# A change to a kernel

A Trainium2 kernel in Tile for eight cores. Each change is traced through the code before it is run; then its result is given, and at the end why.

## The inputs

From the reference program:

~~~python
kernel_name = 'mk_decoder_preln_d1_seqx_r4_3567b8'
~~~

The reference program's inputs, by name, type and shape, before any split over the cores:

~~~text
x: bfloat16 [64, 256, 256]
ctx_1024: bfloat16 [64, 120, 256]
L0_attn_W: bfloat16 [768, 256]
L0_attn_b: bfloat16 [768]
L0_xattn_Wq: bfloat16 [256, 256]
L0_xattn_Wkv: bfloat16 [32, 256]
L0_xattn_Wc: bfloat16 [256, 256]
L0_ffn_W_router: bfloat16 [256, 4]
L0_ffn_W1: bfloat16 [4, 256, 1024]
L0_ffn_b1: bfloat16 [4, 1024]
L0_ffn_Wo: bfloat16 [1024, 256]
L0_ffn_bo: bfloat16 [256]
L0_ffn_ln_gamma: bfloat16 [256]
L0_ffn_ln_beta: bfloat16 [256]
~~~

## The kernel

This version passes the check below. Parts that the changes do not touch are left out, as marked.

~~~python
from concourse import bass, mybir
from concourse.masks import make_identity
from concourse.kernels.custom_comms.mesh import tile_mesh_allgather_device
BF = mybir.dt.bfloat16
F32 = mybir.dt.float32
ALU = mybir.AluOpType
ACTF = mybir.ActivationFunctionType
AX = mybir.AxisListType
GROUPS = [list(range(8))]
NB = 8
M = 120
SCALE = 0.25
NEG = -1.0e30
SORTED = (4, 2, 2)
FIRST = [sum(SORTED[:g]) for g in range(3)]
GROUP = [g for g, n in enumerate(SORTED) for _ in range(n)]
TILES = [n * 2 + 3 for n in SORTED]
CAP = [n * 256 for n in SORTED]
I32 = mybir.dt.int32
U32 = mybir.dt.uint32
LIMIT_SELF = 3600.0 / 540
LIMIT_CROSS = 3600.0 * 16 / 270
def input_shard_spec():
    return {}
class Consts:
    pass
def load_consts(tc, nc, ins, cp, wp):
    c = Consts()
    c.ident = cp.tile([128, 128], BF, name="ident")
    make_identity(nc, c.ident[:])
    raw = [wp.tile([128, 2, 1024], BF, tag=f"raw{i}", name=f"raw{i}") for i in range(2)]
# ... lines 32 to 34 left out
    brow = wp.tile([1, 512], BF, name="brow")
# ... lines 36 to 44 left out
    c.wr = cp.tile([128, 2, 4], BF, name="wr")
    c.rows = raw[1][0:1, 1280:1792].rearrange("p (a c) -> p a c", c=256)
    c.bo = cp.tile([1, 256], BF, name="bo")
    c.wo = cp.tile([128, 8, 256], BF, name="wo")
    c.ones = cp.tile([128, 256], BF, name="ones")
    nc.vector.memset(c.ones[:], 1.0)
    c.kz = [cp.tile([128, 2, 8, 256], BF, name=f"kz{i}") for i in range(3)]
    nc.vector.memset(c.kz[0][:], 0.0)
    c.prio = cp.tile([128, 2, 4], F32, name="prio")
    for e in range(4):
        nc.gpsimd.memset(c.prio[:, :, e:e + 1], float(4 - e))
    c.mhalf = cp.tile([128, 2], F32, name="mhalf")
    nc.gpsimd.memset(c.mhalf[:], -0.5)
    c.eps = cp.tile([128, 2], F32, name="eps")
    nc.gpsimd.memset(c.eps[:, 0:1], 1e-5)
    nc.gpsimd.memset(c.eps[:, 1:2], 0.0)
    c.wkeo = cp.tile([128, 2, 2, 4, 32], BF, name="wkeo")
    nc.gpsimd.memset(c.wkeo[:], 0.0)
    return c
def load_late(nc, ins, c):
    nc.sync.dma_start(out=c.wr[:], in_=ins["L0_ffn_W_router"][:, :].rearrange("(k p) e -> p k e", p=128))
    nc.sync.dma_start(out=c.rows[:, 0, :], in_=ins["L0_ffn_ln_gamma"][:].unsqueeze(0))
    nc.sync.dma_start(out=c.rows[:, 1, :], in_=ins["L0_ffn_ln_beta"][:].unsqueeze(0))
    nc.sync.dma_start(out=c.bo[0:1, :], in_=ins["L0_ffn_bo"][:].unsqueeze(0))
    nc.sync.dma_start(out=c.wo[:], in_=ins["L0_ffn_Wo"][:, :].rearrange("(i p) o -> p i o", p=128))
def transposed_weight(nc, ps, c, dst, src, lo, hi, act=False):
    for i in range(lo, hi):
        pt = ps.tile([128, 2, 128], BF, tag="mm", name="wt_ps")
        for k in range(2):
            nc.tensor.transpose(pt[:, k, :], src[:, i, k * 128:(k + 1) * 128], c.ident[:])
        if act and i % 2:
            nc.scalar.copy(out=dst[:, :, i * 128:(i + 1) * 128], in_=pt[:])
        else:
            nc.vector.tensor_copy(out=dst[:, :, i * 128:(i + 1) * 128], in_=pt[:])
def prep_biases(nc, cp, ps, c):
    c.wT = cp.tile([128, 2, 768], BF, name="wT")
    c.bqv = cp.tile([128, 2], F32, name="bqv")
    pt = ps.tile([128, 2, 1], F32, tag="mm", name="bq_ps")
    for i in range(2):
        nc.tensor.matmul(pt[:, i, :], lhsT=c.brow[:, i * 128:(i + 1) * 128], rhs=c.ones[0:1, 0:1], start=True, stop=True)
    nc.vector.tensor_copy(out=c.bqv[:], in_=pt[:, :, 0])
    c.bvb = cp.tile([128, 2, 256], F32, name="bvb")
    pb = ps.tile([128, 2, 256], F32, tag="mm", name="bv_ps")
    for j in range(2):
        nc.tensor.matmul(pb[:, j, :], lhsT=c.ones[0:1, 0:128], rhs=c.brow[:, 256:512], start=True, stop=True)
    nc.vector.tensor_copy(out=c.bvb[:], in_=pb[:])
def prep_xattn_weights(nc, cp, ps, c):
    c.wqT = cp.tile([128, 2, 256], BF, name="wqT")
    transposed_weight(nc, ps, c, c.wqT, c.wq_raw, 0, 2)
    c.wcT = cp.tile([128, 2, 256], BF, name="wcT")
    transposed_weight(nc, ps, c, c.wcT, c.wc_raw, 0, 2)
    c.wkvT = cp.tile([128, 2, 32], BF, name="wkvT")
    pt = ps.tile([128, 2, 32], BF, tag="mm", name="wkvt_ps")
# ... lines 98 to 104 left out
def prep_late(nc, cp, ps, c):
    c.gb = cp.tile([128, 2, 256], F32, name="gb")
    gps = ps.tile([128, 2, 256], F32, tag="mm", name="gb_ps")
    nc.tensor.matmul(gps[:], lhsT=c.ones[0:1, 0:128], rhs=c.rows, start=True, stop=True)
    nc.vector.tensor_copy(out=c.gb[:], in_=gps[:])
    c.bob = cp.tile([128, 256], F32, name="bob")
    bps = ps.tile([128, 256], F32, tag="mm", name="bo_ps")
    nc.tensor.matmul(bps[:], lhsT=c.ones[0:1, 0:128], rhs=c.bo[:], start=True, stop=True)
    nc.vector.tensor_copy(out=c.bob[:], in_=bps[:])
def ln_stats(nc, wk, x, tag):
    st = wk.tile([128, 2, 6], F32, tag=tag + "st", name="ln_st")
    mv = wk.tile([128, 2, 2], F32, tag=tag + "mv", name="ln_mv")
    for j in range(2):
        nc.vector.bn_stats(out=st[:, j, :], in_=x[:, j, :])
        nc.vector.bn_aggr(out=mv[:, j, :], in_=st[:, j, :])
    return mv
def rstd_act(nc, wk, c, mv, tag, ret=False):
    r = wk.tile([128, 2], F32, tag=tag + "rs", name="rs")
    nc.scalar.activation(out=r[:], in_=mv[:, :, 1], func=ACTF.Ln, bias=c.eps[:, 0:1])
    last = nc.scalar.activation(out=r[:], in_=r[:], func=ACTF.Exp, scale=-0.5)
    return (r, last) if ret else r
def rstd_pool(nc, wk, c, mv, eps, tag):
    r = wk.tile([128, 2], F32, tag=tag + "rs", name="rs")
    nc.vector.tensor_scalar(out=r[:], in0=mv[:, :, 1], scalar1=eps, scalar2=None, op0=ALU.add)
    nc.gpsimd.tensor_tensor(out=r[:], in0=r[:], in1=c.mhalf[:], op=ALU.pow)
    return r
def ln_apply(eng, x, mv, r, out):
    for j in range(2):
        eng.tensor_scalar(out=out[:, j, :], in0=x[:, j, :], scalar1=mv[:, j, 0:1], scalar2=r[:, j:j + 1],
                          op0=ALU.subtract, op1=ALU.mult)
def transpose_tokens(nc, wk, ps, c, src, tag, bufs=None):
    pt = ps.tile([128, 2, 256], BF, tag="mm", name="tt_ps")
    for j in range(2):
        for k in range(2):
            nc.tensor.transpose(pt[:, k, j * 128:(j + 1) * 128], src[:, j, k * 128:(k + 1) * 128], c.ident[:])
    dst = wk.tile([128, 2, 256], BF, tag=tag, name=tag, bufs=bufs)
    nc.vector.tensor_copy(out=dst[:], in_=pt[:])
    return dst
def normalize_half(nc, wk, pv, out):
    r = wk.tile([128, 2, 8, 1], F32, tag="nh_r", name="nh_r")
    nc.vector.reciprocal(out=r[:], in_=pv[:, :, :, 16:17])
    nc.vector.tensor_tensor(out=out.rearrange("p j (h d) -> p j h d", h=8), in0=pv[:, :, :, 0:16],
                            in1=r[:].to_broadcast([128, 2, 8, 16]), op=ALU.mult)
class Phase1:
    def __init__(self, nc, wk, pst, ps, c, xin, cin, x1, x2, st):
        self.nc, self.wk, self.pst, self.ps, self.c = nc, wk, pst, ps, c
        self.xin, self.cin, self.x1, self.x2, self.st = xin, cin, x1, x2, st
        self.d = [{} for _ in range(NB)]
        self.steps = []
    def at(self, slot, prio, fn, *a):
        self.steps.append((slot, prio, len(self.steps), fn, a))
    def plan(self):
        for b in range(NB):
            t = 12 * b
            if b > 0:
                offs = (1, 2, 3, 4, 5, 6, 8) if b == 1 else (t - 20, t - 19, t - 15, t - 14, t - 12, t - 10, t - 9)
                fns = (self.p_stats, self.p_rstd, self.p_apply, self.p_trans, self.p_q, self.p_k, self.p_v)
                for o, fn in zip(offs, fns):
                    self.at(o, 5, fn, b)
            for m in range(2):
                for i in range(4):
                    s0 = t + 6 * m + i
                    self.at(s0 - 1, 0, self.a_s, b, m, i)
                    self.at(s0, 1, self.a_exp, b, m, i)
                    self.at(s0 + (2.5 if i == 3 else 2), 2, self.a_pv, b, m, i)
                self.at(t + 6 * m + 6, 3, self.a_norm, b, m)
            u = t + 12
            self.at(t + 7, 6, self.ctx_kvt, b)
            self.at(t + 10, 6, self.ctx_mk, b)
            o = (1, 2, 2.5, 3, 4, 5, 6.5) if b == NB - 1 else (1, 2, 3, 4.5, 5.5, 6.5, 9)
            self.at(u + o[0], 4, self.b_stats, b)
            self.at(u + o[1], 4, self.b_rstd, b)
# ... lines 177 to 180 left out
            self.at(u + o[6], 3, self.b_count, b)
            s1, sm, w = (8, 2, u + 13) if b == NB - 1 else (10, 6, u + 20)
            for m in range(2):
                for i in range(2):
# ... lines 185 to 187 left out
                    self.at(s0 + 1, 2, self.l_pv, b, m, i)
                self.at(u + s1 + sm * m + (2 if sm == 2 else 3), 3, self.l_norm, b, m)
            if b == NB - 1:
                o = (0, 1, 1.3, 1.6, 1.9, 2.5, 3.6, 4.6)
            else:
                o = (0, 1, 2, 3, 4) + ((5.5, 7.5, 9) if b == NB - 2 else (8, 10, 12))
            fns = (self.o_trans, self.o_proj, self.r_stats, self.r_rstd, self.r_apply, self.r_trans, self.r_logits,
                   self.r_place)
            for k, fn in enumerate(fns):
                self.at(w + o[k], 4 if k < 6 else 9, fn, b)
    def run(self):
        for _, _, _, fn, a in sorted(self.steps, key=lambda e: e[:3]):
            fn(*a)
    def p_stats(self, b):
        self.d[b]["mv"] = ln_stats(self.nc, self.wk, self.xin[b], "a")
    def p_rstd(self, b):
        self.d[b]["r"] = rstd_act(self.nc, self.wk, self.c, self.d[b]["mv"], "a")
    def p_apply(self, b):
        d = self.d[b]
        d["xn"] = self.wk.tile([128, 2, 256], BF, tag="xna", name="xna", bufs=2)
        ln_apply(self.nc.vector, self.xin[b], d["mv"], d["r"], d["xn"])
    def p_trans(self, b):
        d = self.d[b]
        d["xnT"] = transpose_tokens(self.nc, self.wk, self.ps, self.c, d["xn"], "xnTa", 2)
    def p_q(self, b):
        self.p_qk(b, 0)
    def p_k(self, b):
        self.p_qk(b, 1)
    def p_qk(self, b, which):
        nc, c, d = self.nc, self.c, self.d[b]
        xnT = d["xnT"]
        pq = self.ps.tile([128, 2, 256], F32, tag="mm", name="pq")
# ... lines 220 to 224 left out
        if which == 0:
            d["q"] = self.wk.tile([128, 2, 256], BF, tag="qT", name="qT")
            nc.vector.tensor_tensor(out=d["q"][:], in0=pq[:], in1=c.bqv[:].unsqueeze(2).to_broadcast([128, 2, 256]),
                                    op=ALU.add)
        else:
            kz = d["kz"] = c.kz[b % 3]
            kT = self.wk.tile([128, 2, 256], BF, tag="kT", name="kT", bufs=2)
            nc.vector.tensor_copy(out=kT[:], in_=pq[:])
            for h in range(8):
                eng = nc.scalar if b == 0 and h % 2 else nc.sync
                eng.dma_start(out=kz[16 * h:16 * h + 16, :, h, :], in_=kT[16 * h:16 * h + 16, :, :])
    def p_v(self, b):
        nc, c, d = self.nc, self.c, self.d[b]
        xnT = d["xnT"]
        v = d["v"] = self.wk.tile([128, 2, 16, 17], BF, tag="v", name="v")
        nc.gpsimd.memset(v[:, :, :, 16:17], 1.0)
        pvv = self.ps.tile([128, 2, 256], F32, tag="mm", name="pvv")
        for s in range(2):
            for k in range(2):
                nc.tensor.matmul(pvv[:, s, :], lhsT=xnT[:, k, s * 128:(s + 1) * 128], rhs=c.wT[:, k, 512:768],
                                 start=(k == 0), stop=(k == 1))
        nc.vector.tensor_tensor(out=v[:, :, :, 0:16], in0=pvv[:].rearrange("p s (h d) -> p s h d", h=16),
                                in1=c.bvb[:].rearrange("p s (h d) -> p s h d", h=16), op=ALU.add)
    def a_s(self, b, m, i):
        nc, d = self.nc, self.d[b]
        kz, q = d["kz"], d["q"]
        sp = d["sp", m, i] = self.ps.tile([128, 2, 512], F32, tag="S", name="sp")
        for e in range(2):
            h = i * 2 + e
            nc.tensor.matmul(sp[:, e, 128:384], lhsT=kz[:, m, h, 0:128], rhs=q[:, m, 0:256], start=True, stop=True)
            nc.tensor.matmul(sp[:, e, 0:128], lhsT=kz[:, m, h, 128:256], rhs=q[:, m, 128:256], start=True, stop=True)
    def a_exp(self, b, m, i):
        nc, d = self.nc, self.d[b]
        sp = d.pop(("sp", m, i))
        pT = d["pT", m, i] = self.wk.tile([128, 2, 3, 128], BF, tag="pT", name="pT", bufs=5)
        nc.scalar.activation(out=pT[:].rearrange("p h b t -> p h (b t)"), in_=sp[:, :, 0:384], func=ACTF.Exp,
                             scale=SCALE)
        nc.gpsimd.affine_select(out=pT[:, :, 0:2, :], in_=pT[:, :, 0:2, :], pattern=[[0, 2], [0, 2], [1, 128]],
                                compare_op=ALU.is_ge, fill=0.0, base=0, channel_multiplier=-1)
    def a_pv(self, b, m, i):
        nc, d = self.nc, self.d[b]
        if i == 0:
            d["pva"] = self.ps.tile([128, 2, 8, 17], F32, tag="pv", name="pva")
        pv, v = d["pva"], d["v"]
        pT = d.pop(("pT", m, i))
        for gi in range(2):
            hl = i * 2 + gi
            h = m * 8 + hl
            nc.tensor.matmul(pv[:, 0, hl, :], lhsT=pT[:, gi, 1, :], rhs=v[:, 0, h, :], start=True, stop=True)
            nc.tensor.matmul(pv[:, 1, hl, :], lhsT=pT[:, gi, 2, :], rhs=v[:, 0, h, :], start=True, stop=False)
            nc.tensor.matmul(pv[:, 1, hl, :], lhsT=pT[:, gi, 0, :], rhs=v[:, 1, h, :], start=False, stop=True)
    def a_norm(self, b, m):
        nc, d = self.nc, self.d[b]
        at = self.wk.tile([128, 2, 128], F32, tag="at", name="at", bufs=2)
        normalize_half(nc, self.wk, d["pva"], at[:])
        if m == 0:
            self.x1[b] = self.wk.tile([128, 2, 256], F32, tag="x1", name="x1", bufs=4)
        cs = slice(m * 128, m * 128 + 128)
        nc.gpsimd.tensor_tensor(out=self.x1[b][:, :, cs], in0=at[:], in1=self.xin[b][:, :, cs], op=ALU.add)
    def ctx_kvt(self, b):
        nc, c, d, ctx = self.nc, self.c, self.d[b], self.cin[:, b, :]
        pt = self.ps.tile([128, 2, M], BF, tag="mm", name="ct_ps")
        for k in range(2):
            nc.tensor.transpose(pt[:, k, :], ctx[:, k * 128:(k + 1) * 128], c.ident[0:M, 0:M])
        d["kvT"] = self.wk.tile([128, 2, M], BF, tag="kvT", name="kvT")
        nc.vector.tensor_copy(out=d["kvT"][:], in_=pt[:])
    def ctx_mk(self, b):
        nc, c, d = self.nc, self.c, self.d[b]
        kvT = d["kvT"]
        mk = d["mk"] = self.wk.tile([128, 2, M], BF, tag="mk", name="mk")
        pm = self.ps.tile([128, 2 * M + 16], F32, tag="mm", name="mk_ps")
# ... lines 296 to 304 left out
        d["vx"] = self.wk.tile([M, 17], F32, tag="vx", name="vx")
        nc.gpsimd.memset(d["vx"][:, 16:17], 1.0)
        nc.vector.tensor_copy(out=d["vx"][:, 0:16], in_=pm[0:M, 2 * M:2 * M + 16])
    def b_stats(self, b):
        self.d[b]["mv"] = ln_stats(self.nc, self.wk, self.x1[b], "b")
    def b_rstd(self, b):
        self.d[b]["r"] = rstd_act(self.nc, self.wk, self.c, self.d[b]["mv"], "b")
    def b_apply(self, b):
        d = self.d[b]
        d["xn"] = self.wk.tile([128, 2, 256], BF, tag="xnb", name="xnb", bufs=2)
        ln_apply(self.nc.vector, self.x1[b], d["mv"], d["r"], d["xn"])
    def b_trans(self, b):
        d = self.d[b]
        d["xnT"] = transpose_tokens(self.nc, self.wk, self.ps, self.c, d["xn"], "xnTb")
    def b_q(self, b):
        nc, c, d = self.nc, self.c, self.d[b]
        xnT = d["xnT"]
        pq = self.ps.tile([128, 2, 256], F32, tag="mm", name="pq2")
        for m in range(2):
            for k in range(2):
                nc.tensor.matmul(pq[:, m, :], lhsT=c.wqT[:, k, m * 128:(m + 1) * 128], rhs=xnT[:, k, :],
                                 start=(k == 0), stop=(k == 1))
        d["qT"] = self.wk.tile([128, 2, 256], BF, tag="qT2", name="qT2")
        nc.scalar.copy(out=d["qT"][:], in_=pq[:])
    def b_pick(self, b):
        nc, wk, d = self.nc, self.wk, self.d[b]
        qT, kvT = d["qT"], d["kvT"]
        sc = self.ps.tile([128, 2, M], F32, tag="mm", name="sc")
# ... lines 333 to 336 left out
        mx = wk.tile([128, 2, 1], F32, tag="xmx", name="xmx")
        nc.vector.reduce_max(out=mx[:], in_=sc[:], axis=AX.X)
        oh = d["oh"] = wk.tile([128, 2, M], BF, tag="xoh", name="xoh")
        nc.vector.tensor_tensor(out=oh[:], in0=sc[:], in1=mx[:].to_broadcast([128, 2, M]), op=ALU.is_equal)
        nm = wk.tile([128, 2, 1], F32, tag="xnm", name="xnm")
        nc.vector.reduce_sum(out=nm[:], in_=oh[:], axis=AX.X)
        nrb = d["nrb"] = wk.tile([128, 2, 1], BF, tag="xnrb", name="xnrb")
        with nc.allow_low_precision(reason="1/ties is a reciprocal of a small integer"):
            nc.vector.reciprocal(out=nrb[:], in_=nm[:])
    def b_count(self, b):
        nc, d = self.nc, self.d[b]
        cn = self.ps.tile([M, 1], F32, tag="mm", name="cn")
        for j in range(2):
            nc.tensor.matmul(cn[:], lhsT=d["oh"][:, j, :], rhs=d["nrb"][:, j, :], start=(j == 0), stop=(j == 1))
        d["vc"] = self.wk.tile([M, 17], BF, tag="vc", name="vc")
        nc.vector.tensor_scalar(out=d["vc"][:], in0=d["vx"][:], scalar1=cn[:], scalar2=None, op0=ALU.mult)
    def l_s(self, b, m, i):
        nc, d = self.nc, self.d[b]
        sp = d["lp", m, i] = self.ps.tile([M, 2, 2, 256], F32, tag="S", name="lp")
        for eo in range(2):
            for gi in range(2):
                rows = slice(32 * (i * 2 + gi), 32 * (i * 2 + gi) + 32)
                nc.tensor.matmul(sp[:, gi, eo, :], lhsT=d["mk"][rows, eo, :], rhs=d["qT"][rows, m, :], start=True,
                                 stop=True)
    def l_exp(self, b, m, i):
        nc, d = self.nc, self.d[b]
        sp = d.pop(("lp", m, i))
        pT = d["pX", m, i] = self.wk.tile([M, 4, 256], BF, tag="pX", name="pX")
        self.last = nc.scalar.activation(out=pT[:].rearrange("p h t -> p (h t)"), in_=sp[:].rearrange("p a b t -> p (a b t)"),
                             func=ACTF.Exp, scale=SCALE)
    def l_pv(self, b, m, i):
        nc, d = self.nc, self.d[b]
        if i == 0:
            d["pvb"] = self.ps.tile([128, 2, 8, 17], F32, tag="pv", name="pvb")
        pT = d.pop(("pX", m, i))
        for hh in range(4):
            for j in range(2):
                nc.tensor.matmul(d["pvb"][:, j, i * 4 + hh, :], lhsT=pT[:, hh, j * 128:(j + 1) * 128], rhs=d["vc"][:],
                                 start=True, stop=True)
    def l_norm(self, b, m):
        d = self.d[b]
        if m == 0:
            d["ao"] = self.wk.tile([128, 2, 256], BF, tag="ao", name="ao", bufs=2)
        normalize_half(self.nc, self.wk, d["pvb"], d["ao"][:, :, m * 128:m * 128 + 128])
    def o_trans(self, b):
        d = self.d[b]
        d["aoT"] = transpose_tokens(self.nc, self.wk, self.ps, self.c, d["ao"], "aoT", 2)
    def o_proj(self, b):
        nc, c, d = self.nc, self.c, self.d[b]
        py = self.ps.tile([128, 2, 256], F32, tag="mm", name="py")
        for j in range(2):
            for k in range(2):
                nc.tensor.matmul(py[:, j, :], lhsT=d["aoT"][:, k, j * 128:(j + 1) * 128], rhs=c.wcT[:, k, :],
                                 start=(k == 0), stop=(k == 1))
        self.x2[b] = self.wk.tile([128, 2, 256], F32, tag="x2", name="x2", bufs=NB)
        nc.vector.tensor_tensor(out=self.x2[b][:], in0=py[:], in1=self.x1[b][:], op=ALU.add)
    def r_stats(self, b):
        self.d[b]["mv"] = ln_stats(self.nc, self.wk, self.x2[b], "c")
    def r_rstd(self, b):
        self.d[b]["r"] = rstd_pool(self.nc, self.wk, self.c, self.d[b]["mv"], 1e-5, "c")
    def r_apply(self, b):
        d = self.d[b]
        d["xn3"] = self.wk.tile([128, 2, 256], BF, tag="xn3", name="xn3", bufs=3)
        ln_apply(self.nc.vector, self.x2[b], d["mv"], d["r"], d["xn3"])
    def r_trans(self, b):
        d = self.d[b]
        d["xnT3"] = transpose_tokens(self.nc, self.wk, self.ps, self.c, d["xn3"], "xnTc", 2)
    def r_logits(self, b):
        nc, wk, ps, c, d = self.nc, self.wk, self.ps, self.c, self.d[b]
        xn, xnT = d["xn3"], d["xnT3"]
        lg = ps.tile([128, 2, 4], F32, tag="mm", name="lg")
# ... lines 408 to 411 left out
        mx = wk.tile([128, 2, 1], F32, tag="rmx", name="rmx")
        nc.vector.reduce_max(out=mx[:], in_=lg[:], axis=AX.X)
        eq = wk.tile([128, 2, 4], F32, tag="req", name="req")
# ... lines 415 to 420 left out
    def r_place(self, b):
        self.moe.place(b, self.d[b]["xn3"])
class Moe:
    def __init__(self, tc, nc, ins, cp, wp, dp, wk, ps, c, x2, last, share):
        self.tc, self.nc, self.ins, self.wp, self.wk, self.ps, self.c = tc, nc, ins, wp, wk, ps, c
        self.x2, self.last, self.share = x2, last, share
        G = range(len(SORTED))
        self.xs = [dp.tile([4 * CAP[g], 256], BF, name=f"xs{g}") for g in G]
        self.ys = [dp.tile([TILES[g] * 128, 256], F32, name=f"ys{g}") for g in G]
        self.oh = [cp.tile([128, 2 * SORTED[g], 4], BF, name=f"moh{g}") for g in G]
        self.run = [cp.tile([128, 2 * SORTED[g] + 1, 4], BF, name=f"mrun{g}") for g in G]
        self.pos = [cp.tile([128, 2 * SORTED[g]], F32, name=f"mpos{g}") for g in G]
        self.idx = [cp.tile([128, 2 * SORTED[g]], I32, name=f"midx{g}") for g in G]
        self.gix = [cp.tile([128, 2 * SORTED[g]], I32, name=f"mgix{g}") for g in G]
        self.tab = [cp.tile([1, TILES[g]], I32, name=f"mtab{g}") for g in G]
        self.tri = cp.tile([128, 128], BF, name="mtri")
        self.one = cp.tile([128, 128], BF, name="mone")
        self.ebase = [cp.tile([128, 4], F32, name=f"mebase{g}") for g in G]
        self.tio = cp.tile([128, max(TILES)], F32, name="mtio")
        self.brow = cp.tile([4, 1024], BF, name="mbrow")
        self.bcol = cp.tile([128, 4, 8], F32, name="mbcol")
        self.bias = [cp.tile([128, TILES[g], 8], F32, name=f"mbias{g}") for g in G]
        self.zero = cp.tile([128, 256], BF, name="mzero")
        self.sent = [[] for _ in G]
        self.t = [[{} for _ in range(TILES[g])] for g in G]
    def setup(self):
# ... lines 447 to 459 left out
    def bias_columns(self):
        nc = self.nc
        pt = self.ps.tile([128, 8, 4], BF, tag="mm", name="b1_ps")
        for i in range(8):
            nc.tensor.transpose(pt[:, i, :], self.brow[:, i * 128:i * 128 + 128], self.c.ident[0:4, 0:4])
        col = self.wk.tile([128, 4, 8], F32, tag="bcol", name="bcol", bufs=1)
        nc.vector.tensor_copy(out=col[:].rearrange("p e i -> p i e"), in_=pt[:])
        nc.vector.tensor_copy(out=self.bcol[:, 0, :], in_=col[:, 0, :])
        nc.vector.tensor_tensor(out=self.bcol[:, 1:4, :], in0=col[:, 1:4, :], in1=col[:, 0:3, :], op=ALU.subtract)
    def blank(self, g):
        rows = self.xs[g][:, :].rearrange("(n p) c -> p n c", p=128)
        n = 4 * CAP[g] // 128
        self.nc.sync.dma_start(out=rows, in_=self.zero[:].unsqueeze(1).to_broadcast([128, n, 256]))
    def onehot(self, b):
        j = 2 * (b - FIRST[GROUP[b]])
        return self.oh[GROUP[b]][:, j:j + 2, :]
    def count(self, b):
        g = GROUP[b]
        for j in range(2 * (b - FIRST[g]), 2 * (b - FIRST[g]) + 2):
            self.nc.gpsimd.tensor_tensor(out=self.run[g][:, j + 1, :], in0=self.run[g][:, j, :],
                                         in1=self.oh[g][:, j, :], op=ALU.add)
    def place(self, b, xn):
        nc, g = self.nc, GROUP[b]
        j0 = 2 * (b - FIRST[g])
        pr = self.ps.tile([128, 2, 4], F32, tag="mm", name="pr")
# ... lines 485 to 487 left out
        r = self.wk.tile([128, 2, 4], F32, tag="mr", name="mr")
# ... lines 489 to 492 left out
        for j in range(2):
            s = nc.gpsimd.indirect_dma_start(
                out=self.xs[g][:, :], out_offset=bass.IndirectOffsetOnAxis(
                    ap=self.idx[g][:, j0 + j:j0 + j + 1].bitcast(U32), axis=0),
                in_=xn[:, j, :], in_offset=None)
            for e in self.sent[g]:
                self.tc.declare_no_dep(s.ins, e, reason="every token has a row of its own")
            self.sent[g].append(s.ins)
    def route(self, g):
        nc, wk, n2, nt = self.nc, self.wk, 2 * SORTED[g], TILES[g]
        pc = self.ps.tile([128, 4], F32, tag="mm", name="pc")
        nc.tensor.matmul(pc[:], lhsT=self.one[:], rhs=self.run[g][:, n2, :], start=True, stop=True)
        n = wk.tile([128, 4], I32, tag=f"rn{g}", name="rn", bufs=1)
        nc.vector.tensor_scalar(out=n[:], in0=pc[:], scalar1=127.0, scalar2=None, op0=ALU.add)
        nc.vector.tensor_single_scalar(n[:], n[:], 7, op=ALU.arith_shift_right)
        t = wk.tile([128, 4], F32, tag=f"rt{g}", name="rt", bufs=1)
        nc.vector.tensor_copy(out=t[:], in_=n[:])
        cu = wk.tile([128, 5], F32, tag=f"rc{g}", name="rc", bufs=1)
# ... lines 511 to 513 left out
        w = wk.tile([128, 4], F32, tag=f"rw{g}", name="rw", bufs=1)
        nc.vector.tensor_scalar(out=w[:], in0=t[:], scalar1=-128.0, scalar2=float(CAP[g]), op0=ALU.mult, op1=ALU.add)
        row = wk.tile([128, nt], F32, tag=f"rr{g}", name="rr", bufs=1)
        bias = self.bias[g]
        nc.vector.tensor_copy(out=bias[:], in_=self.bcol[:, 0:1, :].to_broadcast([128, nt, 8]))
        nc.vector.tensor_scalar(out=row[:], in0=self.tio[:, 0:nt], scalar1=128.0, scalar2=None, op0=ALU.mult)
        m = wk.tile([128, nt], F32, tag=f"rm{g}", name="rm", bufs=2)
        v = wk.tile([128, nt, 8], F32, tag=f"rv{g}", name="rv", bufs=2)
        for e in range(3):
            nc.vector.tensor_scalar(out=m[:], in0=self.tio[:, 0:nt], scalar1=cu[:, e + 1:e + 2], scalar2=None, op0=ALU.is_ge)
            nc.vector.scalar_tensor_tensor(out=row[:], in0=m[:], scalar=w[:, e:e + 1], in1=row[:], op0=ALU.mult,
                                           op1=ALU.add)
            nc.vector.tensor_tensor(out=v[:], in0=m[:].unsqueeze(2).to_broadcast([128, nt, 8]),
                                    in1=self.bcol[:, e + 1:e + 2, :].to_broadcast([128, nt, 8]), op=ALU.mult)
            nc.vector.tensor_tensor(out=bias[:], in0=bias[:], in1=v[:], op=ALU.add)
        nc.vector.tensor_scalar(out=self.tab[g][:], in0=row[0:1, :], scalar1=float(4 * CAP[g] - 128), scalar2=None, op0=ALU.min)
        d = wk.tile([128, 4], F32, tag=f"rd{g}", name="rd", bufs=1)
        nc.vector.scalar_tensor_tensor(out=d[:], in0=cu[:, 0:4], scalar=128.0, in1=self.ebase[g][:], op0=ALU.mult,
                                       op1=ALU.subtract)
        q = wk.tile([128, n2, 4], F32, tag=f"rq{g}", name="rq", bufs=1)
        nc.vector.tensor_tensor(out=q[:], in0=self.oh[g][:], in1=d[:].unsqueeze(1).to_broadcast([128, n2, 4]),
                                op=ALU.mult)
        o = wk.tile([128, n2], F32, tag=f"ro{g}", name="ro", bufs=1)
        nc.vector.reduce_sum(out=o[:], in_=q[:], axis=AX.X)
        nc.vector.tensor_tensor(out=self.gix[g][:], in0=o[:], in1=self.pos[g][:], op=ALU.add)
    def load(self, g, t):
        nc, wk, d = self.nc, self.wk, self.t[g][t]
        row = nc.values_load(self.tab[g][0:1, t:t + 1], engines=[mybir.EngineType.SP], min_val=0, max_val=4 * CAP[g] - 128)
        e = row // CAP[g]
        d["xt"] = wk.tile([128, 256], BF, tag="xt", name="xt", bufs=13)
        nc.sync.dma_start(out=d["xt"][:], in_=self.xs[g][bass.ds(row, 128), :])
        n = self.loads = getattr(self, "loads", -1) + 1
        pool, tag = (wk, "mw") if n % 4 < 2 else (self.wp, f"raw{n % 4 - 2}")
        d["w"] = pool.tile([128, 2, 1024], BF, tag=tag, name="mw", bufs=2 if pool is wk else 1)
        nc.sync.dma_start(out=d["w"][:],
                          in_=self.ins["L0_ffn_W1"][bass.ds(e, 1), :, :].rearrange("e (k p) i -> p (e k) i", p=128))
    def turn(self, g, t):
        nc, wk, c, d = self.nc, self.wk, self.c, self.t[g][t]
        pt = self.ps.tile([128, 2, 128], BF, tag="mm", name="xs_ps")
        for k in range(2):
            nc.tensor.transpose(pt[:, k, :], d["xt"][:, k * 128:(k + 1) * 128], c.ident[:])
        d["x"] = wk.tile([128, 2, 128], BF, tag="xsT", name="xsT", bufs=3)
        nc.vector.tensor_copy(out=d["x"][:], in_=pt[:])
    def hidden(self, g, t, early):
        nc, wk, c, d = self.nc, self.wk, self.c, self.t[g][t]
        x = d["x"]
        ph = self.ps.tile([128, 8, 128], F32, tag="S", name="ph")
# ... lines 561 to 564 left out
        hp = d["hp"] = wk.tile([128, 8, 128], BF, tag="hp", name="hp", bufs=11)
        bias = self.bias[g][:, t, :]
        if early:
            nc.scalar.copy(out=hp[:], in_=ph[:])
            nc.gpsimd.tensor_tensor(out=hp[:], in0=hp[:], in1=bias.unsqueeze(2).to_broadcast([128, 8, 128]), op=ALU.add)
        else:
            with self.tc.issue_after(self.last().ins):
                for i in range(8):
                    nc.scalar.activation(out=hp[:, i, :], in_=ph[:, i, :], func=ACTF.Gelu, bias=bias[:, i:i + 1])
    def late_gelu(self, g, t):
        hp = self.t[g][t]["hp"]
        with self.tc.issue_after(self.last().ins):
            self.nc.scalar.activation(out=hp[:], in_=hp[:], func=ACTF.Gelu)
    def out(self, g, t):
        nc, wk, c, d = self.nc, self.wk, self.c, self.t[g][t]
        py = self.ps.tile([128, 1, 256], F32, tag="pv", name="fy")
        for i in range(8):
            nc.tensor.matmul(py[:, 0, :], lhsT=d["hp"][:, i, :], rhs=c.wo[:, i, :], start=(i == 0), stop=(i == 7))
        xb = wk.tile([128, 256], F32, tag="xb", name="xb", bufs=2)
        nc.gpsimd.tensor_tensor(out=xb[:], in0=d["xt"][:], in1=c.bob[:], op=ALU.add)
        z = d["z"] = wk.tile([128, 256], F32, tag="z", name="z", bufs=5)
        nc.vector.tensor_tensor(out=z[:], in0=py[:, 0, :], in1=xb[:], op=ALU.add)
        st = wk.tile([128, 6], F32, tag="zst", name="zst")
        mv = d["mv"] = wk.tile([128, 2], F32, tag="zmv", name="zmv")
        nc.vector.bn_stats(out=st[:], in_=z[:])
        nc.vector.bn_aggr(out=mv[:], in_=st[:])
        r = d["r"] = wk.tile([128, 1], F32, tag="zr", name="zr")
        nc.vector.tensor_scalar(out=r[:], in0=mv[:, 1:2], scalar1=1e-12, scalar2=None, op0=ALU.add)
        nc.gpsimd.tensor_tensor(out=r[:], in0=r[:], in1=c.mhalf[:, 0:1], op=ALU.pow)
    def norm(self, g, t):
        nc, c, d = self.nc, self.c, self.t[g][t]
        z, mv, r = d["z"], d["mv"], d["r"]
        nc.vector.scalar_tensor_tensor(out=z[:], in0=z[:], scalar=mv[:, 0:1], in1=c.gb[:, 0, :], op0=ALU.subtract,
                                       op1=ALU.mult)
        nc.vector.tensor_scalar(out=z[:], in0=z[:], scalar1=r[:], scalar2=None, op0=ALU.mult)
        nc.gpsimd.dma_start(out=self.ys[g][t * 128:t * 128 + 128, :], in_=z[:])
    def beta(self, b):
        x2 = self.x2[b]
        self.nc.gpsimd.tensor_tensor(out=x2[:], in0=x2[:], in1=self.c.gb[:, 1:2, :].to_broadcast([128, 2, 256]),
                                     op=ALU.add)
    def final(self, b):
        nc, wk, g = self.nc, self.wk, GROUP[b]
        j0 = 2 * (b - FIRST[g])
        y = wk.tile([128, 2, 256], F32, tag="yg", name="yg", bufs=2)
        for j in range(2):
            nc.gpsimd.indirect_dma_start(
                out=y[:, j, :], out_offset=None, in_=self.ys[g][:, :],
                in_offset=bass.IndirectOffsetOnAxis(ap=self.gix[g][:, j0 + j:j0 + j + 1].bitcast(U32), axis=0))
        xo = wk.tile([128, 2, 256], BF, tag="xo", name="xo", bufs=2)
        nc.vector.tensor_tensor(out=xo[:], in0=y[:], in1=self.x2[b][:], op=ALU.add)
        self.share(b, xo)
def slow_layer_norm(nc, wk, c, x, out, eps, tag):
    st = wk.tile([128, 2, 6], F32, tag="ln_st", name="ln_st")
    mv = wk.tile([128, 2, 2], F32, tag="ln_mv", name="ln_mv")
    for j in range(2):
        nc.vector.bn_stats(out=st[:, j, :], in_=x[:, j, :])
        nc.vector.bn_aggr(out=mv[:, j, :], in_=st[:, j, :])
    rs = wk.tile([128, 2], F32, tag="ln_rs", name="ln_rs")
    nc.gpsimd.tensor_scalar(out=rs[:], in0=mv[:, :, 1], scalar1=eps, scalar2=None, op0=ALU.add)
    nc.gpsimd.tensor_tensor(out=rs[:], in0=rs[:], in1=c.mhalf[:], op=ALU.pow)
    for j in range(2):
        nc.vector.tensor_scalar(out=out[:, j, :], in0=x[:, j, :], scalar1=mv[:, j, 0:1], scalar2=rs[:, j:j + 1],
                                op0=ALU.subtract, op1=ALU.mult)
def slow_normalize_heads(nc, wk, pv, out):
    r = wk.tile([128, 16, 1], F32, tag="nh_r", name="nh_r")
    nc.vector.reciprocal(out=r[:], in_=pv[:, :, 16:17])
    nc.vector.tensor_tensor(out=out.rearrange("p (h d) -> p h d", h=16), in0=pv[:, :, 0:16],
                            in1=r[:].to_broadcast([128, 16, 16]), op=ALU.mult)
def slow_softmax_rows(nc, wk, ps, c, s_ps, n, tag):
    mx = wk.tile([128, 1], F32, tag="sm_mx", name="sm_mx")
    nc.vector.reduce_max(out=mx[:], in_=s_ps[:, 0:n], axis=AX.X)
    nb = wk.tile([128, 1], F32, tag="sm_nb", name="sm_nb")
    nc.vector.tensor_scalar(out=nb[:], in0=mx[:], scalar1=-SCALE, scalar2=None, op0=ALU.mult)
    p = wk.tile([128, 256], BF, tag="sm_p", name="sm_p")
    nc.scalar.activation(out=p[:, 0:n], in_=s_ps[:, 0:n], func=ACTF.Exp, bias=nb[:], scale=SCALE)
    return p
def slow_self_attn(nc, wk, ps, c, x, x1):
    xn = wk.tile([128, 2, 256], BF, tag="xn", name="xn")
    slow_layer_norm(nc, wk, c, x, xn, 1e-5, "a")
    xnT = transpose_tokens(nc, wk, ps, c, xn, "xnT")
    qT = wk.tile([128, 2, 256], BF, tag="qT", name="qT")
    kE = wk.tile([128, 2, 256], BF, tag="kE", name="kE")
    kO = wk.tile([128, 2, 256], BF, tag="kO", name="kO")
    for which in range(2):
        pq = ps.tile([128, 2, 256], F32, tag="mm", name="pq")
# ... lines 650 to 654 left out
        if which == 0:
            nc.vector.tensor_tensor(out=qT[:], in0=pq[:], in1=c.bqv[:].unsqueeze(2).to_broadcast([128, 2, 256]),
                                    op=ALU.add)
        else:
            nc.vector.tensor_scalar(out=kE[:], in0=pq[:], scalar1=c.me[:], scalar2=None, op0=ALU.mult)
            nc.vector.tensor_scalar(out=kO[:], in0=pq[:], scalar1=c.mo[:], scalar2=None, op0=ALU.mult)
    v = wk.tile([128, 2, 16, 17], BF, tag="v", name="v")
    nc.gpsimd.memset(v[:, :, :, 16:17], 1.0)
    pvv = ps.tile([128, 2, 256], F32, tag="mm", name="pvv")
# ... lines 664 to 669 left out
    pv = [ps.tile([128, 16, 17], F32, tag="pv", name=f"pv{j}") for j in range(2)]
    for hp in range(8):
        m, g = hp // 4, hp % 4
        rows = slice(32 * g, 32 * g + 32)
        pT = wk.tile([128, 2, 3, 128], BF, tag="pT", name="pT")
        for eo in range(2):
            kk = kE if eo == 0 else kO
            for j in range(2):
                n = 128 * (j + 1)
                sp = ps.tile([128, 512], F32, tag="S", name="spt")
# ... lines 680 to 683 left out
                pt = ps.tile([128, 2, 128], BF, tag="mm", name="pt_ps")
# ... lines 685 to 696 left out
    for j in range(2):
        at = wk.tile([128, 256], F32, tag="at", name="at")
        slow_normalize_heads(nc, wk, pv[j], at[:])
        nc.gpsimd.tensor_tensor(out=x1[:, j, :], in0=at[:], in1=x[:, j, :], op=ALU.add)
def slow_ctx_prep(nc, wk, ps, c, ctx):
    pt = ps.tile([128, 2, M], BF, tag="mm", name="ct_ps")
    for k in range(2):
        nc.tensor.transpose(pt[:, k, :], ctx[:, k * 128:(k + 1) * 128], c.ident[0:M, 0:M])
    kvT = wk.tile([128, 2, M], BF, tag="kvT", name="kvT")
    nc.vector.tensor_copy(out=kvT[:], in_=pt[:])
    mk = wk.tile([128, 2, M], BF, tag="mk", name="mk")
    pm = ps.tile([128, 2, M], F32, tag="mm", name="mk_ps")
# ... lines 709 to 713 left out
    vx = wk.tile([M, 17], F32, tag="vx", name="vx")
    nc.gpsimd.memset(vx[:, 16:17], 1.0)
    pm2 = ps.tile([M, 16], F32, tag="mm", name="mv_ps")
# ... lines 717 to 720 left out
def slow_cross_attn(nc, wk, ps, c, x1, x2, prep):
    kvT, mk, vx = prep
    xn = wk.tile([128, 2, 256], BF, tag="xn", name="xn2")
    slow_layer_norm(nc, wk, c, x1, xn, 1e-5, "b")
    xnT = transpose_tokens(nc, wk, ps, c, xn, "xnT")
    pq = ps.tile([128, 2, 256], F32, tag="mm", name="pq2")
# ... lines 727 to 730 left out
    qT = wk.tile([128, 2, 256], BF, tag="qT2", name="qT2")
    nc.vector.tensor_copy(out=qT[:], in_=pq[:])
    sc = ps.tile([128, 2, M], F32, tag="mm", name="sc")
# ... lines 734 to 737 left out
    mx = wk.tile([128, 2, 1], F32, tag="xmx", name="xmx")
    nc.vector.reduce_max(out=mx[:], in_=sc[:], axis=AX.X)
    oh = wk.tile([128, 2, M], BF, tag="xoh", name="xoh")
    nc.vector.tensor_tensor(out=oh[:], in0=sc[:], in1=mx[:].to_broadcast([128, 2, M]), op=ALU.is_equal)
    nm = wk.tile([128, 2, 1], F32, tag="xnm", name="xnm")
    nc.vector.reduce_sum(out=nm[:], in_=oh[:], axis=AX.X)
    nr = wk.tile([128, 2, 1], F32, tag="xnr", name="xnr")
    nc.vector.reciprocal(out=nr[:], in_=nm[:])
    nrb = wk.tile([128, 2, 1], BF, tag="xnrb", name="xnrb")
    nc.vector.tensor_copy(out=nrb[:], in_=nr[:])
    cn = ps.tile([M, 1], F32, tag="mm", name="cn")
    for j in range(2):
        nc.tensor.matmul(cn[:], lhsT=oh[:, j, :], rhs=nrb[:, j, :], start=(j == 0), stop=(j == 1))
    vc = wk.tile([M, 17], BF, tag="vc", name="vc")
    nc.vector.tensor_scalar(out=vc[:], in0=vx[:], scalar1=cn[:], scalar2=None, op0=ALU.mult)
    cr = ps.tile([1, M], F32, tag="mm", name="cr")
    for j in range(2):
        nc.tensor.matmul(cr[:], lhsT=nrb[:, j, :], rhs=oh[:, j, :], start=(j == 0), stop=(j == 1))
    pen = wk.tile([1, M], BF, tag="pen", name="pen")
    nc.vector.tensor_scalar(out=pen[:], in0=cr[:], scalar1=0.0, scalar2=NEG, op0=ALU.is_equal, op1=ALU.mult)
    pp = ps.tile([128, M], F32, tag="mm", name="pen_ps")
    nc.tensor.matmul(pp[:], lhsT=c.ones[0:1, 0:128], rhs=pen[:], start=True, stop=True)
    penb = wk.tile([128, M], F32, tag="penb", name="penb")
    nc.vector.tensor_copy(out=penb[:], in_=pp[:])
    pv = [ps.tile([128, 16, 17], F32, tag="pv", name=f"xpv{j}") for j in range(2)]
    for hq in range(4):
        m = hq // 2
        pT = wk.tile([M, 4, 256], BF, tag="pX", name="pX")
        for hh in range(4):
            g = (hq % 2) * 2 + hh // 2
            rows = slice(32 * g, 32 * g + 32)
            for j in range(2):
                sp = ps.tile([128, 512], F32, tag="S", name="lpt")
# ... lines 771 to 774 left out
                pt = ps.tile([M, 128], BF, tag="mm", name="px_ps")
# ... lines 776 to 781 left out
    ao = wk.tile([128, 2, 256], BF, tag="ao", name="ao", bufs=2)
# ... lines 783 to 785 left out
    py = ps.tile([128, 2, 256], F32, tag="mm", name="py")
# ... lines 787 to 791 left out
def slow_ffn_dense(nc, wk, ps, c, x2, xo):
    xn = wk.tile([128, 2, 256], BF, tag="xn3", name="xn3")
    slow_layer_norm(nc, wk, c, x2, xn, 1e-5, "c")
    xnT = transpose_tokens(nc, wk, ps, c, xn, "xnT")
    lg = ps.tile([128, 2, 4], F32, tag="mm", name="lg")
# ... lines 797 to 800 left out
    mx = wk.tile([128, 2, 1], F32, tag="rmx", name="rmx")
    nc.vector.reduce_max(out=mx[:], in_=lg[:], axis=AX.X)
    eq = wk.tile([128, 2, 4], F32, tag="req", name="req")
# ... lines 804 to 806 left out
    oh = wk.tile([128, 2, 4], F32, tag="roh", name="roh")
    nc.vector.tensor_tensor(out=oh[:], in0=eq[:], in1=mx[:].to_broadcast([128, 2, 4]), op=ALU.is_equal)
    ohb = wk.tile([128, 2, 4], BF, tag="rohb", name="rohb")
    nc.vector.tensor_copy(out=ohb[:], in_=oh[:])
    pt = ps.tile([4, 256], BF, tag="mm", name="oht_ps")
    for j in range(2):
        nc.tensor.transpose(pt[:, j * 128:(j + 1) * 128], ohb[:, j, :], c.ident[:])
    ohT = wk.tile([4, 256], BF, tag="ohT", name="ohT")
    nc.vector.tensor_copy(out=ohT[:], in_=pt[:])
    xmT = wk.tile([128, 4, 2, 256], BF, tag="xmT", name="xmT")
    for j in range(2):
        xm = wk.tile([128, 4, 256], BF, tag="xm", name="xm")
# ... lines 819 to 821 left out
        pt = ps.tile([128, 8, 128], BF, tag="mm", name="xm_ps")
# ... lines 823 to 827 left out
    hT = wk.tile([128, 8, 256], BF, tag="hT", name="hT")
    for i2 in range(4):
        ph = ps.tile([128, 2, 256], F32, tag="S", name="ph")
# ... lines 831 to 838 left out
    py = ps.tile([128, 2, 256], F32, tag="mm", name="fy")
# ... lines 840 to 844 left out
    y = wk.tile([128, 2, 256], F32, tag="y", name="y")
    nc.vector.tensor_tensor(out=y[:], in0=py[:], in1=xn[:], op=ALU.add)
    z = wk.tile([128, 2, 256], F32, tag="z", name="z")
# ... lines 848 to 853 left out
def slow_path(tc, nc, ins, x, ctx, out, c):
# ... lines 855 to 858 left out
    ):
        c.w1 = sc.tile([128, 4, 2, 1024], BF, name="w1")
        for e in range(4):
            nc.sync.dma_start(out=c.w1[:, e, :, :], in_=ins["L0_ffn_W1"][e, :, :].rearrange("(k p) i -> p k i", p=128))
        c.b1 = sc.tile([4, 1024], BF, name="b1")
        nc.sync.dma_start(out=c.b1[:], in_=ins["L0_ffn_b1"][:, :])
        pidx = sc.tile([128, 1], mybir.dt.int32, name="pidx")
        nc.gpsimd.iota(pidx[:], pattern=[[0, 1]], base=0, channel_multiplier=1)
        podd = sc.tile([128, 1], mybir.dt.int32, name="podd")
        nc.vector.tensor_single_scalar(podd[:], pidx[:], 16, op=ALU.bitwise_and)
        c.mo = sc.tile([128, 1], F32, name="mo")
        nc.vector.tensor_scalar(out=c.mo[:], in0=podd[:], scalar1=1.0 / 16, scalar2=None, op0=ALU.mult)
        c.me = sc.tile([128, 1], F32, name="me")
        nc.vector.tensor_scalar(out=c.me[:], in0=podd[:], scalar1=-1.0 / 16, scalar2=1.0, op0=ALU.mult, op1=ALU.add)
        c.triadd = sc.tile([128, 128], F32, name="triadd")
# ... lines 874 to 876 left out
        with tc.For_i(0, 64, 1) as i:
            xb = wk.tile([128, 2, 256], BF, name="xb")
            nc.sync.dma_start(out=xb[:], in_=x[bass.ds(i, 1), :, :].rearrange("b (j p) c -> p (b j) c", p=128))
            cb = wk.tile([M, 256], BF, name="cb")
            nc.sync.dma_start(out=cb[:], in_=ctx[bass.ds(i, 1), :, :].rearrange("b m c -> m (b c)"))
            x1 = wk.tile([128, 2, 256], F32, name="sx1")
            x2 = wk.tile([128, 2, 256], F32, name="sx2")
            xo = wk.tile([128, 2, 256], BF, name="sxo")
# ... lines 885 to 889 left out
class Bound:
    def __init__(self, nc, cp, wk, ps, c):
        self.nc, self.cp, self.wk, self.ps, self.c = nc, cp, wk, ps, c
        self.sums = cp.tile([128, 4, 2], F32, name="bsums")
        self.sq = cp.tile([16, NB, M], BF, name="mksq")
        self.k2 = cp.tile([1, 2], F32, name="k2")
        self.bd = cp.tile([128, 128], F32, name="bd")
    def corners(self):
        nc = self.nc
        self.e = e = self.wk.tile([8, 128], BF, tag="be", name="be", bufs=1)
        nc.gpsimd.memset(e[:], 1.0)
        nc.gpsimd.affine_select(out=e[:], in_=e[:], pattern=[[1, 128]], compare_op=ALU.is_ge, fill=0.0, base=0,
                                channel_multiplier=-16)
        nc.gpsimd.affine_select(out=e[:], in_=e[:], pattern=[[-1, 128]], compare_op=ALU.is_ge, fill=0.0, base=15,
                                channel_multiplier=16)
    def blocks(self):
        nc, e = self.nc, self.e
        pb = self.ps.tile([128, 128], F32, tag="mm", name="bd_ps")
        nc.tensor.matmul(pb[:], lhsT=e[:], rhs=e[:], start=True, stop=True)
        nc.vector.tensor_copy(out=self.bd[:], in_=pb[:])
    def gram(self, i):
# ... lines 911 to 913 left out
        g = self.ps.tile([128, 2, 128], F32, tag="mm", name="gram")
# ... lines 915 to 918 left out
        t = self.wk.tile([128, 2, 128], F32, tag="bt", name="bt", bufs=1)
# ... lines 920 to 922 left out
    def keys(self, half):
        nc = self.nc
        p = self.ps.tile([1, 4, M], F32, tag="mm", name="k2_ps")
        nc.tensor.matmul(p[:], lhsT=self.c.ones[0:16, 0:1], rhs=self.sq[:, half * 4:half * 4 + 4, :], start=True,
                         stop=True)
        nc.vector.reduce_max(out=self.k2[:, half:half + 1], in_=p[:].rearrange("p b m -> p (b m)"), axis=AX.X)
    def fold(self):
        nc, wk, c = self.nc, self.wk, self.c
        nc.vector.tensor_copy(out=self.sums[:, 3, :], in_=c.bqv[:])
        r = wk.tile([128, 4, 1], BF, tag="br", name="br", bufs=1)
        nc.vector.reduce_max(out=r[:], in_=self.sums[:], axis=AX.X, apply_absolute_value=True)
        p = self.ps.tile([1, 4, 128], F32, tag="mm", name="br_ps")
        for i in range(4):
            nc.tensor.matmul(p[:, i, :], lhsT=r[:, i, :], rhs=c.ident[:], start=True, stop=True)
        m = self.m = wk.tile([1, 4, 1], F32, tag="bm", name="bm", bufs=1)
        nc.vector.reduce_max(out=m[:], in_=p[:], axis=AX.X)
    def decide(self, flag):
# ... lines 940 to 945 left out
        k = wk.tile([1, 1], F32, tag="bk", name="bk", bufs=1)
# ... lines 947 to 953 left out
def kernel(tc, ins, outs):
    nc = tc.nc
    x, ctx, out = ins["x"], ins["ctx_1024"], outs[0]
    pid = nc.partition_id()
    with tc.sbuf_pool(name="const", bufs=1) as cp:
        c, flags = fast_path(tc, nc, ins, x, ctx, out, pid, cp)
        top = cp.tile([128, 1], F32, name="top")
        nc.vector.reduce_max(out=top[:], in_=flags[:].rearrange("p r f -> p (r f)"), axis=AX.X)
        topi = cp.tile([128, 1], mybir.dt.int32, name="topi")
        nc.vector.tensor_copy(out=topi[:], in_=top[:])
        unsafe = nc.values_load(topi[0:1, 0:1], min_val=0, max_val=1)
        with tc.If(unsafe > 0):
            slow_path(tc, nc, ins, x, ctx, out, c)
def fast_path(tc, nc, ins, x, ctx, out, pid, cp):
    with (
# ... lines 969 to 972 left out
        tc.tile_pool(name="rows", bufs=1, space=bass.MemoryType.DRAM) as dp,
    ):
        nc.scalar.preload_act_table_set("natural_log_exp_and_others")
        xin = [cp.tile([128, 2, 256], BF, name=f"xin{b}") for b in range(NB)]
        def load_x(b):
            nc.sync.dma_start(out=xin[b][:], in_=x[bass.ds(pid * NB + b, 1), :, :].rearrange("b (j p) c -> p (b j) c", p=128))
        load_x(0)
        c = load_consts(tc, nc, ins, cp, wp)
        load_x(1)
        cin = cp.tile([M, NB, 256], BF, name="cin")
        nc.sync.dma_start(out=cin[:], in_=ctx[bass.ds(pid * NB, NB), :, :].rearrange("b m c -> m b c"))
        for b in range(2, NB):
            load_x(b)
        load_late(nc, ins, c)
        x1 = [None] * NB
        x2 = [None] * NB
        rr, rh = ([[] for _ in range(NB)] for _ in range(2))
        ph = Phase1(nc, wk, pst, ps, c, xin, cin, x1, x2, rr)
        o = out.rearrange("(r b) (j p) c -> b p r j c", b=NB, p=128)
        kz3 = cp.tile([128, 2, 8, 256], BF, name="kz3")
        landed = [None] * NB
        def share(b, xo):
            buf = (c.kz + [kz3])[b % 4]
            every = landed[b] = buf[:].rearrange("p m h t -> p (m h t)").rearrange("p (r f) -> p r f", r=8)
            tile_mesh_allgather_device(tc, every, xo[:].rearrange("p j c -> p (j c)"), "R p f -> S p R f",
                                       replica_groups=GROUPS, stream=b % 4)
        def store(b):
            for j in range(2):
                nc.sync.dma_start(out=o[b, :, :, j, :], in_=landed[b][:, :, j * 256:(j + 1) * 256])
        ph.bound = bound = Bound(nc, cp, wk, ps, c)
        flag = cp.tile([128, 8], BF, name="flag")
        flags = cp.tile([128, 8, 8], BF, name="flags")
        def check():
            bound.decide(flag)
            tile_mesh_allgather_device(tc, flags[:], flag[:], "R p f -> S p R f", replica_groups=GROUPS, stream=4)
        ph.moe = moe = Moe(tc, nc, ins, cp, wp, dp, wk, ps, c, x2, lambda: ph.last, share)
        with tc.manual_schedule(engines={mybir.EngineType.PE, mybir.EngineType.SP}):
            with tc.high_priority():
                ph.p_stats(0)
                ph.p_rstd(0)
# ... lines 1013 to 1024 left out
            ph.at(3, 9, prep_late, nc, cp, ps, c)
            ph.at(2, 9, moe.setup)
            nc.sync.dma_start(out=moe.brow[:], in_=ins["L0_ffn_b1"][:, :])
            ph.at(14, 9, moe.bias_columns)
            for g in range(3):
                ph.at((6, 20, 26)[g], 9, moe.blank, g)
            n = 12 * NB
            ph.at(81, 9, moe.route, 0)
            for t in range(TILES[0]):
                ph.at(83 + t if t < 4 else n - 4.5 + t, 9, moe.load, 0, t)
                ph.at(n - 2 + t, 8, moe.turn, 0, t)
                ph.at(n - 1 + t, 8, moe.hidden, 0, t, True)
                ph.at(n + 13, 8, moe.late_gelu, 0, t)
                ph.at(n + 13 + 0.35 * t, 8, moe.out, 0, t)
                ph.at(n + 13.4 + 0.35 * t, 8, moe.norm, 0, t)
            ph.at(104.5, 9, moe.route, 1)
            z = n + 18
            ph.at(z, 9, moe.route, 2)
            for g, f in ((1, n + 15.2), (2, n + 22)):
                for t in range(TILES[g]):
                    ph.at(106.6 + 0.1 * t if g == 1 else z + 0.2 + 0.01 * t, 9, moe.load, g, t)
                    ph.at(f - 0.7 + 0.9 * t, 7, moe.turn, g, t)
                    ph.at(f + 0.9 * t, 8, moe.hidden, g, t, False)
                    ph.at(f + 1.85 + 0.9 * t, 8, moe.out, g, t)
                    ph.at(f + 2.75 + 0.9 * t, 8, moe.norm, g, t)
            for b in range(NB):
                g = GROUP[b]
                ph.at((n + 17, n + 20, n + 23)[g], 9, moe.beta, b)
                ph.at((n + 17.5, n + 24, n + 31)[g], 9, moe.final, b)
                ph.at((n + 18.1, n + 26, n + 32)[g], 9, store, b)
            ph.at(0, 9, bound.corners)
# ... lines 1056 to 1065 left out
~~~

## The check

Each version is built for the chip and then run in the instruction-level simulator with its race detector on. The run must end, and the outputs must be finite and agree with the reference within bounds. A version can fail by a data race, a semaphore race, a deadlock, NaN or inf, wrong values, a read of memory that it has not written, or a refusal by the build. The simulator fills memory that was never written with NaN and refuses most reads of bytes that still belong to an earlier tile. Tile gives a tile its slot at its first write; tiles of one tag take their slots in the order in which the code first writes them, while other ready work may be reordered; a deadlock over slots is found when the kernel is built.

## Change 1, to the kernel above

~~~diff
--- before.py
+++ after.py
@@ -194,7 +194,10 @@
             fns = (self.o_trans, self.o_proj, self.r_stats, self.r_rstd, self.r_apply, self.r_trans, self.r_logits,
                    self.r_place)
             for k, fn in enumerate(fns):
-                self.at(w + o[k], 4 if k < 6 else 9, fn, b)
+                self.at(w + o[k], 4 if k < 6 else 9, self.first if b == NB - 1 else fn, *((fn, b) if b == NB - 1 else (b,)))
+    def first(self, fn, *a):
+        with self.moe.tc.high_priority():
+            fn(*a)
     def run(self):
         for _, _, _, fn, a in sorted(self.steps, key=lambda e: e[:3]):
             fn(*a)
@@ -541,7 +544,11 @@
         row = nc.values_load(self.tab[g][0:1, t:t + 1], engines=[mybir.EngineType.SP], min_val=0, max_val=4 * CAP[g] - 128)
         e = row // CAP[g]
         d["xt"] = wk.tile([128, 256], BF, tag="xt", name="xt", bufs=13)
-        nc.sync.dma_start(out=d["xt"][:], in_=self.xs[g][bass.ds(row, 128), :])
+        r = nc.sync.dma_start(out=d["xt"][:], in_=self.xs[g][bass.ds(row, 128), :])
+        for s in self.sent[g]:
+            self.tc.add_manual_dep(r.ins, s.name, mybir.DependencyInfo(mybir.DependencyClass.Sync,
+                                                                       mybir.DependencyReason.DATA),
+                                   reason="a tile has rows of any token")
         n = self.loads = getattr(self, "loads", -1) + 1
         pool, tag = (wk, "mw") if n % 4 < 2 else (self.wp, f"raw{n % 4 - 2}")
         d["w"] = pool.tile([128, 2, 1024], BF, tag=tag, name="mw", bufs=2 if pool is wk else 1)
@@ -1039,11 +1046,11 @@
                 ph.at(n + 13.4 + 0.35 * t, 8, moe.norm, 0, t)
             ph.at(104.5, 9, moe.route, 1)
             z = n + 18
-            ph.at(z, 9, moe.route, 2)
+            ph.at(z, 9, ph.first, moe.route, 2)
             for g, f in ((1, n + 15.2), (2, n + 22)):
                 for t in range(TILES[g]):
                     ph.at(106.6 + 0.1 * t if g == 1 else z + 0.2 + 0.01 * t, 9, moe.load, g, t)
-                    ph.at(f - 0.7 + 0.9 * t, 7, moe.turn, g, t)
+                    ph.at(f - 0.7 + 0.9 * t, 7, ph.first, moe.turn, g, t)
                     ph.at(f + 0.9 * t, 8, moe.hidden, g, t, False)
                     ph.at(f + 1.85 + 0.9 * t, 8, moe.out, g, t)
                     ph.at(f + 2.75 + 0.9 * t, 8, moe.norm, g, t)
@@ -1051,7 +1058,7 @@
                 g = GROUP[b]
                 ph.at((n + 17, n + 20, n + 23)[g], 9, moe.beta, b)
                 ph.at((n + 17.5, n + 24, n + 31)[g], 9, moe.final, b)
-                ph.at((n + 18.1, n + 26, n + 32)[g], 9, store, b)
+                ph.at((n + 18.235 + 0.01 * b, n + 26, n + 32)[g], 9, store, b)
             ph.at(0, 9, bound.corners)
             ph.at(16, 9, bound.blocks)
             for i in range(3):
~~~

### Trace

1. The diff, hunk by hunk.
 - `plan`: the eight steps o_trans to r_place of b = 7 are now called through a new method `first`, which wraps them in `self.moe.tc.high_priority()`. Slots and sort priorities stay.
 - `load`: the DMA into `xt` (tag "xt", 13 slots) is named `r`, and gets one manual Sync edge per entry of `self.sent[g]`. DRAM buffer `xs[g]`.
 - Schedule: `moe.route` for group 2 and `moe.turn` for groups 1 and 2 go through `ph.first`. PSUM tag "mm", SBUF tag "xsT" (3 slots), the r*2 tags.
 - Stores of group 0: slot n + 18.1 becomes n + 18.235 + 0.01·b. This is the SP queue, reading `landed[b]` in kz0 to kz2 and kz3.

2. Do the arguments reach the right function? For b = 7, `*((fn, b) if b == NB - 1 else (b,))` gives `first(fn, 7)`, and `fn(*a)` runs `fn(7)`. For b = 6 the call is `fn(6)`. For route, `ph.first(moe.route, 2)` runs `route(2)`; for turn, `first(moe.turn, g, t)`. Sorting uses `e[:3]`, whose third member is unique, so functions are never compared. `self.moe` is set by `ph.moe = moe = Moe(...)` and `Moe.__init__` stores `tc`, both before run. The call to `run` falls in the left-out part. This closes.

3. Names in `load`: `e = row // CAP[g]` is set before the new loop, whose variable is `s`; the W1 address still uses the right `e`. `r` collides with nothing. `self.sent[g]` holds `s.ins`, so `s.name` is an instruction's name and `r.ins` an instruction.

4. Are the sends already recorded when a load is traced? n = 96.
 - Group 0: b = 3 has t = 36, u = 48, w = 68, r_place at 80; route at 81, first load at 83. Eight sends.
 - Group 1: b = 5 has t = 60, u = 72, w = 92, place at 104; route 104.5, loads from 106.6. Four sends.
 - Group 2: b = 6 has w = 72 + 12 + 20 = 104, place at 113; b = 7 has w = 96 + 13 = 109, place at 113.6. Route at 114, loads from 114.2. Four sends.
 Every edge therefore points from a load to an earlier send. The call's form takes the dependent instruction as an object and the other by name; read so, the edge makes the load wait for the send. The sends run on the gpsimd queue and the load on SP; the Trainium skill's DMA page says that only a completion semaphore orders one DMA after another's data, and a Sync edge asks for that. It cannot make a cycle: a send needs `idx`, `xn3` and the blanked rows, none of which comes from a load of its group.

5. Does the new edge hold SP where the earlier code did not? Group 0's first load needs `tab[0]` from route 0, which depends on `run[0]`, hence on the one-hots of all four batches. The sends of b = 3 are traced at 80, before 83. SP may stall a little, but the work it waits for is on vector, PE and gpsimd, whose inputs are not later SP transfers: `xin` and `cin` load at the start, and the kz DMAs for b = 7 come from p_k at t − 10 with t = 84, that is 74, ahead of 83. For group 1 at 106.6 and group 2 at 114.2 the same holds.

6. Can the moved stores deadlock? SP is in `manual_schedule`, so its order follows the sorted slots. Group 2 loads sit at 114.20, .21, .22, .23, .24, .25, .26; stores at 114.235, .245, .255, .265. The order becomes load 0 to 3, store 0, load 4, store 1, load 5, store 2, load 6, store 3.
 Weight slots: `n % 4` gives two "mw" slots and raw0, raw1, so load n needs hidden of n − 4. Groups hold 11, 7 and 7 tiles; group 2 is n = 18 to 24.
 - Load 0 (18) needs n = 14, group 1 t = 3, hidden at 111.2 + 2.7 = 113.9.
 - Load 3 (21) needs n = 17, group 1 t = 6, hidden at 116.6.
 - Load 4 (22) needs group 2 t = 0, hidden at 118.
 - Load 6 (24) needs group 2 t = 2, hidden at 119.8.
 So store 0 waits behind hidden at 116.6, store 1 behind 118, store 2 behind 118.9, store 3 behind 119.8.

7. Does any of those hiddens need a store? A store is needed by the next share into its buffer: `(c.kz + [kz3])[b % 4]` gives share 4 after store 0, share 5 after store 1, 6 after 2, 7 after 3. Shares 4 and 5 come from final at n + 24 = 120, shares 6 and 7 at 127. Each is traced after the hidden that frees its store. PE up to 119.8 carries turn, hidden and out; out needs `hp`, `xt`, "pv" and "z" slots, released by vector and by norm's gpsimd DMA into `ys`. None reads `y` or `xo`, which only final makes. No cycle on one core.

8. Across cores? Share 4 needs its peers' kz0 free, so peers' store 0; each peer's store 0 depends on its own MoE work and on share 0. Share 0 is traced at 113.5, before every group 2 load, and depends on no group 2 tile. A core never needs share k + 4 of another to reach its own store k. The collective's inner instructions are not printed; their place in SP order relative to the loads is not changed by this diff, only that of the stores.

9. Is the later store still correct data? `landed[b]` is set in `share`, called from final at 113.5, before 114.235. The buffer is next written by share b + 4, traced at 120 or 127, after the store, so Tile sees a write after a read on kz and orders it.

10. The xt slots: load n needs n − 13 released. n = 18 needs tile 5, out at 109 + 1.75 = 110.75; n = 24 needs tile 11, out at 111.2 + 1.85 = 113.05. Both are independent of the new stores. `hp` with 11 slots: n = 20 needs tile 9, out at 112.15. Closed.

11. Does high priority break slots? PE stays in code order, and tags take slots in code order of first writes, so the b = 7 tiles of "cst", "cmv", "crs" and "xn3" still follow those of b = 6. The vector copy of turn writes xsT: group 1 t = 0 at 110.5, with hidden 0.7 later; t + 1 at 111.4. Three slots hold at most a couple live within the group. Early group 0 turns end at 94 + 10 = 104 and their hiddens at 105, before. Priority only picks among ready instructions; data edges through `run`, `tab`, `gix` and PSUM tiles remain. Whether a priority can make the builder seize a slot early is not shown by any printed line; code-order first writes speak against it.

12. Legality: no new operand, tile or engine; no space grows. `DependencyClass.Sync` is a new name beside the known NoSync form; the printed lines do not show it used elsewhere, a small build risk.

13. Weighing: no fault is certain. The riskiest new thing is the SP order in which store 0 to 3 sit behind loads waiting for weight slots; it is closed by `ph.at((n + 17.5, n + 24, n + 31)[g], 9, moe.final, b)`, which puts every dependent share after the freeing hidden. The manual edges only tighten reads of `xs`. The forecast is that the version passes, with slot deadlock as the leading remaining doubt.

Verdict before the run: it passes the check (chance of passing: 77 in 100).

### Result

The version passed the check.

## Why change 1 passed

A near version failed with a data race:

~~~text
concourse.bass_interp.WorkerRaceCondition: Worker process crashed during simulation: 1 (exit code 1), 2 (exit code 1), 3 (exit code 1), 4 (exit code 1), 5 (exit code 1), 6 (exit code 1), 7 (exit code 1), 8 (exit code 1)
Worker 1 raised bass_rust.RaceCondition: Single-core race (core 0)
[cut]
~~~

From that version to this one:

~~~diff
--- before.py
+++ after.py
@@ -545,5 +545,9 @@
         e = row // CAP[g]
         d["xt"] = wk.tile([128, 256], BF, tag="xt", name="xt", bufs=13)
-        nc.sync.dma_start(out=d["xt"][:], in_=self.xs[g][bass.ds(row, 128), :])
+        r = nc.sync.dma_start(out=d["xt"][:], in_=self.xs[g][bass.ds(row, 128), :])
+        for s in self.sent[g]:
+            self.tc.add_manual_dep(r.ins, s.name, mybir.DependencyInfo(mybir.DependencyClass.Sync,
+                                                                       mybir.DependencyReason.DATA),
+                                   reason="a tile has rows of any token")
         n = self.loads = getattr(self, "loads", -1) + 1
         pool, tag = (wk, "mw") if n % 4 < 2 else (self.wp, f"raw{n % 4 - 2}")
~~~

The easiest place to break is the read of `xs[g]` in `load`. `place` scatters each half batch by indirect DMA and calls `declare_no_dep` against every earlier entry of `self.sent[g]`, so Tile keeps no direct edge from one send to another for their writes of `xs[g]`. A wait for one send then need not cover the others, yet a tile's 128 rows, per the edge's `reason`, hold rows of any token. The added loop gives the load a Sync edge to each send: eight for group 0, four each for groups 1 and 2.

The near version has the plain `dma_start` and lacks only that loop; it ended in "Single-core race (core 0)". The message names no pair, but the differing lines add nothing except waits of the load for the sends, which points to a send into `xs[g]` against the load.

The passing kernel also lacks the loop. Why it passes is not shown; its Pool order may have kept the sends as traced, with the load's waits then covering them all. `first` raises the priority of b = 7's steps, and the manual schedule fixes PE and SP but not Pool, so b = 7's sends may go ahead of b = 6's; that order is not shown. The deciding rule comes from the code, `declare_no_dep`. The DMA page agrees: only the completion semaphore orders one DMA after another.

On a chip. No chip run of this version is shown, and a pass in the simulator leaves that open.

The trace in hindsight. The forecast was right. Step 4 decided it: its slots recount (80, 104, 113 and 113.6, loads from 83, 106.6 and 114.2), and it sees that the load waits for every send. It does not quote `declare_no_dep`, so it misses that these edges are necessary; step 11 lists the surviving data edges without `xs`, and step 13 ranks the SP store order as riskiest. That order, 114.235 after load 3 at 114.23, recounts and the pass settles it, as it settles step 12's doubt about the `Sync` form. Step 8 rests on the collective's unprinted inner instructions, step 11 partly on a guess about slots.

To carry over. When a change raises the priority of DMA writes that were declared independent of each other, check that a later read of the whole buffer waits for each write by itself, not for the last one traced.
